# A change to a kernel

A Trainium2 kernel in raw Bass. Each change is traced through the code before it is run; then its result is given, and at the end why.

## The inputs

From the reference program:

~~~python
kernel_name = 'mk_flamingo_gated_d1_seqx_r8_191c3a'
~~~

The reference program's inputs, by name, type and shape:

~~~text
x: float32 [64, 128, 128]
ctx_1024: float32 [64, 77, 128]
g_xattn: float32 [1]
g_ffn: float32 [1]
L0_xattn_wq: float32 [128, 128]
L0_xattn_wk: float32 [128, 128]
L0_xattn_wv: float32 [128, 128]
L0_ffn_Wr: float32 [128, 8]
L0_ffn_br: float32 [8]
L0_ffn_W1: float32 [8, 128, 256]
L0_ffn_b1: float32 [8, 256]
L0_ffn_W2: float32 [8, 256, 128]
L0_ffn_b2: float32 [8, 128]
~~~

## The kernel

This version passes the check below. Parts that the changes do not touch are left out, as marked.

~~~python
from contextlib import ExitStack
import concourse.bass as bass
from concourse import mybir
ALU = mybir.AluOpType
ACT = mybir.ActivationFunctionType
AXIS_X = mybir.AxisListType.X
F32 = mybir.dt.float32
BF16 = mybir.dt.bfloat16
U32 = mybir.dt.uint32
I32 = mybir.dt.int32
EPS = 1e-5
CHUNKS = (12, 12, 12, 12, 8)
DENSE = 8
MAX_LAG = 8
SCORE_LAG = 13
OUT_LAG = 14
ROUTER_LAG = 20
def upper(ap):
    return ap.bitcast(BF16).rearrange("p (n t) -> p n t", t=2)[:, :, 1]
def clip(n, top):
    return max(0, min(n, top))
def flamingo_kernel(nc, x, ctx_t, g_xattn, g_ffn, w_att_t, w_router, b_router, w1, b1, w2, b2, out):
    B, S, D = x.shape
    NG, _, KEYS4 = ctx_t.shape
    NB = B // NG
    KEYS = KEYS4 // NB
    HEADS, DEPTH = 16, D // 16
    PER = 4
    HG = HEADS // PER
    ROWS = 128 // PER
    E = w_router.shape[1]
    HID = w1.shape[1] // E
    HC = HID // 128
    VW = DEPTH + 1
    WIDE = NB * S
    SCALE = 1.0 / float(DEPTH) ** 0.5
    assert S == 128 and D == 128 and NB == 4 and E == 8
    NC = len(CHUNKS)
    SEQ0 = [sum(CHUNKS[:c]) for c in range(NC)]
    QUADS = [(2 * n + 8) // 4 for n in CHUNKS]
    TILES = [4 * q for q in QUADS]
    QUAD0 = [sum(QUADS[:c]) for c in range(NC)]
    NQ = sum(QUADS)
    NMAX, TMAX = max(CHUNKS), max(TILES)
    SB, G0 = sum(CHUNKS), sum(CHUNKS) // NB
    assert SB + DENSE == B and all(n % NB == 0 for n in CHUNKS) and DENSE == 2 * NB
    CHUNK_OF = [c for c, n in enumerate(CHUNKS + (DENSE,)) for _ in range(n)]
    SEQ0.append(SB)
    CHUNK_OF_QUAD = [c for c in range(NC) for _ in range(QUADS[c])]
    LAST_ATT = B + OUT_LAG
    ROUTED = [SEQ0[c] + CHUNKS[c] - NB + ROUTER_LAG for c in range(NC)]
    RANKED = [t + 2 for t in ROUTED]
    PLACED = [t + 5 for t in ROUTED]
    SCATTER_AT, QUAD_AT, ADD_AT = [], [], []
    t = 0
    while len(ADD_AT) < SB:
        late = t >= LAST_ATT
        for _ in range(2):
            last = QUAD0[CHUNK_OF[len(ADD_AT)]] + QUADS[CHUNK_OF[len(ADD_AT)]] - 1 if len(ADD_AT) < SB else NQ
            if len(SCATTER_AT) < SB and PLACED[CHUNK_OF[len(SCATTER_AT)]] < t:
                SCATTER_AT.append(t)
            elif len(QUAD_AT) > last and QUAD_AT[last] + 3 <= t:
                ADD_AT.append(t)
        if len(QUAD_AT) < NQ and t not in RANKED:
            c = CHUNK_OF_QUAD[len(QUAD_AT)]
            whole = SEQ0[c] + CHUNKS[c]
            if len(SCATTER_AT) >= whole and SCATTER_AT[whole - 1] + (2 if late else 4) <= t:
                QUAD_AT.append(t)
        t += 1
    GATHERED = [ADD_AT[b // NB * NB + NB - 1] for b in range(SB)]
    SUM_AT = [GATHERED[b] + (2 if GATHERED[b] >= LAST_ATT else 4 + b % NB // 2) for b in range(SB)]
    assert SUM_AT == sorted(SUM_AT)
    GATED_ALL = B - NB + ROUTER_LAG
    DENSE_AT = []
    t = GATED_ALL + 1
    while len(DENSE_AT) < DENSE // NB * E:
        DENSE_AT.append(t)
        t += 2 if t < QUAD_AT[-1] else 1
    STORE_AT = [SUM_AT[NB * g + NB - 1] + 2 for g in range(G0)] + [DENSE_AT[E - 1] + 2, DENSE_AT[2 * E - 1] + 2]
    SLOTS = max(STORE_AT) + 1
    with ExitStack() as stack:
        def sb(name, shape, dt=F32):
            return stack.enter_context(nc.sbuf_tensor(name, shape, dt))
        def sem(name):
            return stack.enter_context(nc.semaphore(name))
        ident = sb("ident", [128, 128])
        ident_b = sb("ident_b", [128, 128], BF16)
        w_att = sb("w_att", [128, 3 * D])
        wq_sb, wk_sb, wv_sb = w_att[:, 0:D], w_att[:, D:2 * D], w_att[:, 2 * D:3 * D]
        w1_sb = sb("w1_sb", [128, E * HID])
        w1_lo = sb("w1_lo", [128, E * HID], BF16)
        w2_sb = sb("w2_sb", [128, E * HC * D])
        wr_sb = sb("wr_sb", [128, E])
        br_sb = sb("br_sb", [128, E])
        b1_cols = sb("b1_cols", [128, E * HC])
        b2_split = sb("b2_split", [96, E * HID], BF16)
        ones_b = sb("ones_b", [96, 128], BF16)
        gates_in = sb("gates_in", [128, 2])
        tanh_g = sb("tanh_g", [128, 2])
        power = sb("power", [128, NB])
        zeros_b = sb("zeros_b", [128, WIDE], BF16)
        ones_k = sb("ones_k", [2 * PER, HG * KEYS4], BF16)
        ones_sq = sb("ones_sq", [128, 128], BF16)
        before_b = sb("before_b", [128, 128], BF16)
        countdown = sb("countdown", [128, E])
        upto = sb("upto", [128, E, E])
        upto_one = sb("upto_one", [128, E, E])
        tile_rows = sb("tile_rows", [128, NMAX])
        tile_no = sb("tile_no", [128, TMAX])
        xs_all = sb("xs_all", [128, B, D])
        ctx_in = [sb(f"ctx_in{i}", [128, KEYS4]) for i in range(2)]
        stats1 = sb("stats1", [128, 6])
        mv1 = [sb(f"mv1_{i}", [128, NB, 2]) for i in range(2)]
        ve1 = [sb(f"ve1_{i}", [128, NB]) for i in range(2)]
        rstd1 = [sb(f"rstd1_{i}", [128, NB]) for i in range(2)]
        xn1 = sb("xn1", [128, NB, D])
        xT1 = sb("xT1", [128, WIDE])
        q_hl = [sb(f"q_hl{i}", [128, 2, WIDE], BF16) for i in range(2)]
        k_hl = [sb(f"k_hl{i}", [128, 2, KEYS4], BF16) for i in range(2)]
        v_cols = [sb(f"v_cols{i}", [KEYS, NB, HEADS, VW]) for i in range(3)]
        q_st = [sb(f"q_st{i}", [128, HG, WIDE], BF16) for i in range(3)]
        k_st = [sb(f"k_st{i}", [128, HG, NB, PER, KEYS], BF16) for i in range(3)]
        neg_max = sb("neg_max", [128, 2, PER, HG, NB // 2])
        nm_hl = sb("nm_hl", [128, PER, 2, HG * NB // 2], BF16)
        nmT = sb("nmT", [128 // 2, S], BF16)
        probs = [sb(f"probs{h}", [KEYS, PER * S]) for h in range(HG)]
        oT = sb("oT", [128, HG * S])
        o_rden = sb("o_rden", [128, HEADS])
        o_norm = sb("o_norm", [128, HEADS, DEPTH])
        stats2 = sb("stats2", [128, 6])
        mv2 = [sb(f"mv2_{i}", [128, NB, 2]) for i in range(2)]
        ve2 = [sb(f"ve2_{i}", [128, NB]) for i in range(2)]
        rstd2 = [sb(f"rstd2_{i}", [128, NB]) for i in range(2)]
        xn2 = sb("xn2", [128, NB, D])
        xT2 = sb("xT2", [128, WIDE])
        rows = [sb(f"rows{i}", [128, NMAX, 2 * D], BF16) for i in range(2)]
        logits = sb("logits", [128, NMAX, E])
        best = [sb(f"best{k}", [128, NMAX]) for k in range(2)]
        is_best = [sb(f"is_best{k}", [128, NMAX, E]) for k in range(2)]
        ranked = [sb(f"ranked{k}", [128, NMAX, E]) for k in range(2)]
        rank_no = [sb(f"rank_no{k}", [128, NMAX]) for k in range(2)]
        chosen = [sb(f"chosen{k}", [128, NMAX, E]) for k in range(2)]
        masked = sb("masked", [128, NMAX, E])
        both = sb("both", [128, NMAX + 1, E], BF16)
        gap = sb("gap", [128, NMAX])
        gap_exp = sb("gap_exp", [128, NMAX])
        gap_one = sb("gap_one", [128, NMAX])
        gap_inv = sb("gap_inv", [128, NMAX])
        gate = [[sb(f"gate{k}_{i}", [128, NMAX]) for i in range(5)] for k in range(2)]
        gate_all = sb("gate_all", [128, DENSE, E])
        more_rows = sb("more_rows", [128, E, NMAX])
        n_tiles = sb("n_tiles", [128, E])
        tile_end_parts = sb("tile_end_parts", [128, E, E])
        tile_end = sb("tile_end", [128, E])
        row0 = sb("row0", [128, E])
        place = sb("place", [128, NMAX, E])
        placed = [sb(f"placed{k}", [128, NMAX, E]) for k in range(2)]
        at_f = [sb(f"at_f{k}", [128, NMAX]) for k in range(2)]
        at = [[sb(f"at{k}_{i}", [128, NMAX], U32) for i in range(4)] for k in range(2)]
        past = sb("past", [128, TMAX, E])
        past_sum = sb("past_sum", [128, TMAX])
        tile_w = [sb(f"tile_w{i}", [128, TMAX], I32) for i in range(2)]
        tile_b = [sb(f"tile_b{i}", [128, TMAX], I32) for i in range(2)]
        xsT = [sb(f"xsT{i}", [128, 2, 512], BF16) for i in range(3)]
        hidden = sb("hidden", [128, 4, 2, HC, 128])
        ys = [sb(f"ys{i}", [128, 4, D]) for i in range(2)]
        back = [sb(f"back{k}", [128, 16, D]) for k in range(2)]
        dense_rows = q_hl
        dense_hidden = [q_st[i][:].rearrange("p h n -> p (h n)").bitcast(F32).rearrange("p (m n) -> p m n", m=HC)
                        for i in range(2)]
        q_dram = [nc.dram_tensor(f"q_dram{i}", [128, 4, WIDE], BF16).ap() for i in range(2)]
        k_dram = [nc.dram_tensor(f"k_dram{i}", [ROWS, 4, HG, KEYS4], BF16).ap() for i in range(2)]
        nm_dram = [nc.dram_tensor(f"nm_dram{i}", [128 // 2, S], BF16).ap() for i in range(2)]
        xs_dram = [nc.dram_tensor(f"xs_dram{i}", [TMAX * 128, 2 * D], BF16).ap() for i in range(2)]
        ys_dram = [nc.dram_tensor(f"ys_dram{i}", [TMAX * 128, D], F32).ap() for i in range(2)]
        flat = "p a b -> p (a b)"
        b2_rows, b2_rest = (back[k][:].rearrange(flat)[0:96, 0:E * D] for k in range(2))
        def bank(name):
            return stack.enter_context(nc.psum_tensor(name, [128, 512], F32))
        max_bank = bank("max_scores")
        score_bank = [bank("scores0"), bank("scores1")]
        oT_bank = bank("bank_oT")
        o_bank = bank("o")
        group_bank = bank("group")
        hidden_bank = bank("hidden_p")
        y_bank = bank("y")
        router_out = slice(PER * KEYS, PER * KEYS + NB * E)
        def per(name, n):
            return [sem(f"{name}{i}") for i in range(n)]
        s_wa, s_gin, s_w = sem("attention_weights_loaded"), sem("gates_loaded"), sem("expert_weights_loaded")
        s_bias = sem("biases_loaded")
        s_b1c = sem("b1_columns_loaded")
        s_const = sem("constant_planes_stored")
        s_zeros, s_ones = sem("zeros_made"), sem("ones_of_k_made")
        s_dhi, s_dlo, s_drelu, s_dsum = (sem("dense_" + n) for n in ("rows_hi", "rows_lo", "hidden_made", "output_added"))
        s_gall = sem("gates_of_all_experts_step")
        p_dhid, p_dy = sem("pe_dense_hidden"), sem("pe_dense_y")
        s_x = per("x_loaded", NG)
        s_ctx = per("ctx_loaded", 2)
        s_qw, s_kw, s_nw = per("q_stored", 2), per("k_stored", 2), per("max_stored", 2)
        s_qst, s_kst = per("q_stacked", 3), per("k_stacked", 3)
        s_nst = [per("first_max_stacked", 3), per("second_max_stacked", 3)]
        s_clear = per("rows_of_tiles_cleared", 2)
        s_scat = per("rows_scattered", NC)
        s_xs = per("tiles_loaded", 3)
        s_yst = per("outputs_stored", 2)
        s_back = per("outputs_gathered", NG)
        s_out = sem("result_stored")
        s_power, s_ident0, s_ident, s_fill = sem("power_filled"), sem("ident_cleared"), sem("ident_made"), sem("constants_made")
        s_ozero, s_kzero0, s_kzero = sem("bank_oT_cleared"), sem("first_k_stack_cleared"), sem("k_stacks_cleared")
        s_wlo, s_b2s = sem("w1_lo_made"), sem("b2_split_step")
        s_tanh = sem("tanh_made")
        s_bn1, s_mv1, s_ve1, s_rstd1, s_xn1 = (sem(n + "1_made") for n in ("stats", "mean_var", "var_eps", "rstd", "xn"))
        s_bn2, s_mv2, s_ve2, s_rstd2, s_xn2 = (sem(n + "2_made") for n in ("stats", "mean_var", "var_eps", "rstd", "xn"))
        s_xT1, s_qhi, s_qlo, s_khi, s_klo, s_v = (sem(n + "_made") for n in ("xT1", "q_hi", "q_lo", "k_hi", "k_lo", "v"))
        s_max, s_nm, s_nmT = sem("max_made"), sem("max_halves_made"), sem("max_turned")
        s_exp, s_oT, s_rden, s_onorm, s_x1 = (sem(n + "_made") for n in ("exp", "oT", "o_rden", "o_norm", "x1"))
        s_xT2, s_rhi, s_rlo, s_logit = (sem(n + "_made") for n in ("xT2", "rows_hi", "rows_lo", "logits"))
        s_rt, s_gexp, s_place = sem("routing_step"), sem("gap_exp_made"), sem("places_of_experts_made")
        s_relu, s_ys, s_half, s_sum = sem("hidden_made"), sem("ys_made"), sem("first_output_added"), sem("second_output_added")
        p_k, p_xT1, p_q, p_v, p_nm = (sem("pe_" + n) for n in ("k", "xT1", "q", "v", "max_turned"))
        p_max, p_st, p_pv, p_oT = (sem("pe_" + n) for n in ("max_scores", "scores", "values", "o_turned"))
        p_xT2, p_rt, p_rank, p_hid, p_y = (sem("pe_" + n) for n in ("xT2", "router", "ranks", "hidden", "y"))
        CHOSEN, BOTH, GATED, ROUTE = 12, 14, 18, 33
        FILLS = 12
        SIZES = CHUNKS + (DENSE,)
        def active(s):
            return 0 <= s < B
        def group_on(g):
            return 0 <= g < NG
        def place_of(b):
            c = CHUNK_OF[b]
            return c, b - SEQ0[c]
        def quads_at(s):
            return [q for q in range(NQ) if QUAD_AT[q] == s]
        def quads_before(s):
            return len([q for q in range(NQ) if QUAD_AT[q] < s])
        def ranks_before(s):
            return len([c for c in range(NC) if RANKED[c] < s])
        def max_to(b, h):
            return (max_bank, score_bank[0], score_bank[1], y_bank)[h] if b < NB else max_bank
        def dense_before(s):
            return len([n for n in range(len(DENSE_AT)) if DENSE_AT[n] < s])
        def two_banks(q):
            return QUAD_AT[q] >= GATED_ALL
        def dense_at(s):
            return [n for n in range(len(DENSE_AT)) if DENSE_AT[n] == s]
        def slots(slot):
            for t in range(SLOTS):
                slot(t)
        block = stack.enter_context(nc.Block())
        @block.sync
        def _(sp):
            x_g = x.rearrange("(g i) s d -> g s i d", i=NB)
            out_g = out.rearrange("(g i) s d -> g s i d", i=NB)
            def load_x(g):
                sp.dma_start(xs_all[:, NB * g:NB * (g + 1), :], x_g[g]).then_inc(s_x[g], 16)
            def load_ctx(g):
                if g >= 2:
                    sp.wait_ge(p_v, g - 1)
                sp.dma_start(ctx_in[g % 2][:], ctx_t[g]).then_inc(s_ctx[g % 2], 16)
            def store_k(g):
                sp.wait_ge(s_klo, g + 1)
                if g >= 2:
                    sp.wait_ge(s_kst[(g - 2) % 3], 16 * PER * ((g - 2) // 3 + 1))
                for t, half in ((0, 0), (2, 0), (1, 1)):
                    sp.dma_start(k_dram[g % 2][:, t, :, :].rearrange("p h n -> h p n"), k_hl[g % 2][:, half, :]
                                 ).then_inc(s_kw[g % 2], 16)
            def stack_k(g):
                sp.wait_ge(s_kw[g % 2], 48 * (g // 2 + 1))
                if g >= 3:
                    sp.wait_ge(p_st, HG * NB * (g - 2))
                if g < 3:
                    if g == 0:
                        sp.wait_ge(s_kzero0, 1)
                    else:
                        sp.wait_ge(s_kzero, g)
                    sp.wait_ge(s_const, 96)
                planes = k_dram[g % 2].rearrange("p t h (i k) -> (p t) (h i) k", i=NB)
# ... lines 280 to 282 left out
            def store_q(g):
                sp.wait_ge(s_qlo, g + 1)
                if g >= 2:
                    sp.wait_ge(s_qst[(g - 2) % 3], 16 * ((g - 2) // 3 + 1))
                sp.dma_start(q_dram[g % 2][:, 0:2, :], q_hl[g % 2][:, 0:1, :].to_broadcast(
                    [128, 2, WIDE])).then_inc(s_qw[g % 2], 16)
                sp.dma_start(q_dram[g % 2][:, 2, :], q_hl[g % 2][:, 1, :]).then_inc(s_qw[g % 2], 16)
            def stack_q(g):
                sp.wait_ge(s_qw[g % 2], 32 * (g // 2 + 1))
                if g >= 3:
                    sp.wait_ge(p_st, HG * NB * (g - 2))
                sp.dma_start(q_st[g % 3][:], q_dram[g % 2].rearrange("(h p) t n -> (p t) h n", h=HG)
                             ).then_inc(s_qst[g % 3], 16)
            def store_max(g, half):
                sp.wait_ge(s_nmT, 2 * g + half + 1)
                sp.dma_start(nm_dram[half], nmT[:]).then_inc(s_nw[half], 16)
            def stack_max(g, half):
                sp.wait_ge(s_nw[half], 16 * (g + 1))
                sp.dma_start(q_st[g % 3][3::16, :, half * 2 * S:(half + 1) * 2 * S],
                             nm_dram[half].rearrange("(a h i) q -> a h (i q)", a=2 * PER, h=HG)).then_inc(s_nst[half][g % 3], 16)
            def load_tiles(q):
                c = CHUNK_OF_QUAD[q]
                sp.wait_ge(s_scat[c], 32 * CHUNKS[c])
                if q >= 3:
                    sp.wait_ge(p_hid, 2 * (q - 2))
                first = 512 * (q - QUAD0[c])
                for h in range(2):
                    sp.dma_start(xsT[q % 3][:, h, :], xs_dram[c % 2][first:first + 512, h * D:(h + 1) * D],
                                 transpose=True).then_inc(s_xs[q % 3], 16)
            def store_out(g):
                if g < G0:
                    sp.wait_ge(s_sum, NB * (g + 1))
                else:
                    sp.wait_ge(s_dsum, NB * E * (g - G0 + 1))
                sp.dma_start(out_g[g], xs_all[:, NB * g:NB * (g + 1), :]).then_inc(s_out, 16)
            def slot(t):
# ... lines 319 to 339 left out
                for g in range(NG):
                    if t == STORE_AT[g]:
                        store_out(g)
                for q in quads_at(t + 1):
# ... lines 344 to 352 left out
        def _(pe):
            mm = nc.tensor.matmul
            def seq_cut(b, width):
                return slice((b % NB) * width, (b % NB + 1) * width)
            def project_k(g):
                pe.wait_ge(s_ctx[g % 2], 16 * (g // 2 + 1))
                if g >= 4:
                    pe.wait_ge(s_xT2, clip(g - 3, NG))
                elif g >= 1:
                    pe.wait_ge(s_v, g)
                mm(group_bank[:, 0:KEYS4], wk_sb, ctx_in[g % 2][:], start=True, stop=True).then_inc(p_k, 1)
            def turn_x1(g):
                pe.wait_ge(s_klo, g + 1)
                pe.wait_ge(s_xn1, NB * (g + 1))
                for i in range(NB):
                    last = nc.tensor.transpose(group_bank[:, i * S:(i + 1) * S], xn1[:, i, :], ident[:])
                last.then_inc(p_xT1, 1)
            def project_q(g):
                pe.wait_ge(s_xT1, g + 1)
                mm(group_bank[:], wq_sb, xT1[:], start=True, stop=True).then_inc(p_q, 1)
            def project_v(g):
                pe.wait_ge(s_qlo, g + 1)
                for i in range(NB):
                    last = mm(group_bank[0:KEYS, i * D:(i + 1) * D], ctx_in[g % 2][:, i * KEYS:(i + 1) * KEYS], wv_sb,
                              start=True, stop=True, skip_group_check=True)
                last.then_inc(p_v, 1)
            def turn_x2(g):
                pe.wait_ge(s_v, clip(g + 4, NG))
                if g + 4 > NG:
                    pe.wait_ge(s_xT2, g)
                pe.wait_ge(s_xn2, NB * (g + 1))
                for i in range(NB):
                    last = nc.tensor.transpose(group_bank[:, i * S:(i + 1) * S], xn2[:, i, :], ident[:])
                last.then_inc(p_xT2, 1)
# ... lines 387 to 399 left out
            def turn_max(g, half):
                pe.wait_ge(s_nm, 2 * (2 * g + half + 1))
                b = NB * (g + 2) + 2 * half + 1 - OUT_LAG
                if active(b):
                    pe.wait_ge(s_onorm, b + 1)
                nc.tensor.transpose(o_bank[:].bitcast(BF16)[0:64, 0:S], nm_hl[:].rearrange("p j t c -> p (j t c)"),
                                    ident_b[:]).then_inc(p_nm, 1)
            def scores(b, h):
                g = b // NB
                if b % NB == 0 and h == 0:
                    pe.wait_ge(s_nst[0][g % 3], 16 * (g // 3 + 1))
                if b % NB == 2 and h == 0:
                    pe.wait_ge(s_nst[1][g % 3], 16 * (g // 3 + 1))
                if HG * b + h >= 2:
                    pe.wait_ge(s_exp, HG * b + h - 1)
                for j in range(PER):
                    last = mm(score_bank[h % 2][0:KEYS, j * S:(j + 1) * S], k_st[g % 3][:, h, b % NB, j, :],
                              q_st[g % 3][:, h, seq_cut(b, S)], start=True, stop=True, skip_group_check=True)
                last.then_inc(p_st, 1)
# ... lines 419 to 431 left out
            def turn_o(b, t):
                pe.wait_ge(s_oT, b + 1)
                if t % NB == 0 and group_on(t // NB - 3):
                    pe.wait_ge(s_nmT, 2 * (t // NB - 2))
                if t % NB == 2 and group_on(t // NB - 2):
                    pe.wait_ge(s_nmT, 2 * (t // NB - 2) + 1)
                if b:
                    pe.wait_ge(s_onorm, b)
                for h in range(HG):
                    last = nc.tensor.transpose(o_bank[:, h * S:(h + 1) * S], oT[:, h * S:(h + 1) * S], ident[:])
                last.then_inc(p_oT, 1)
            def route(g, t):
                if g == 0:
                    pe.wait_ge(s_bias, 16 * 3)
                pe.wait_ge(s_max, clip(HG * (t - MAX_LAG) + 2, HG * B))
                if g:
                    pe.wait_ge(s_logit, g)
                pe.wait_ge(s_xT2, g + 1)
                for i in range(NB):
                    last = mm(max_bank[:, router_out][:, i * E:(i + 1) * E], xT2[:, i * S:(i + 1) * S], wr_sb[:],
                              start=True, stop=True, skip_group_check=True)
                last.then_inc(p_rt, 1)
            def ranks(c):
                n = CHUNKS[c]
                pe.wait_ge(s_rt, ROUTE * c + BOTH)
                if quads_before(RANKED[c]):
                    pe.wait_ge(s_ys, quads_before(RANKED[c]))
                o = y_bank[:, 0:(n + 1) * E]
                mm(o, before_b[:], both[:, 0:n + 1, :].rearrange("p n e -> p (n e)"), start=True, stop=False,
                   skip_group_check=True)
                for k in range(n):
                    last = mm(o[:, (k + 1) * E:], ones_sq[:], both[:, k:k + 1, :].to_broadcast([128, n - k, E]),
                              start=False, stop=(k == n - 1), skip_group_check=True)
                last.then_inc(p_rank, 1)
            held = {}
            def name_weights(q):
                c = CHUNK_OF_QUAD[q]
                at_tile = 4 * (q - QUAD0[c])
                if at_tile == 0:
                    pe.wait_ge(s_rt, ROUTE * (c + 1))
                _, held[q] = nc.values_load_multi_w_load_instructions(
                    tile_w[c % 2][0:1, at_tile:at_tile + 4], engines=[mybir.EngineType.PE], min_val=0,
                    max_val=(E - 1) * HID, skip_runtime_bounds_check_because="DVE clamps the expert's number to 0..7")
# ... lines 475 to 515 left out
            def dense_units(n):
                g, e = G0 + n // E, n % E
                if n == 0:
                    pe.wait_ge(s_exp, HG * B)
# ... lines 520 to 613 left out
        def _(act):
            copy = nc.scalar.copy
            def clear_k(i):
                copy(k_st[i][:].rearrange("p h i j k -> p (h i) (j k)"), zeros_b[:, None, 0:KEYS4].to_broadcast(
                    [128, HG * NB, KEYS4])).then_inc(s_kzero, 1)
            def turned_max(g, half):
                k = 2 * g + half
                act.wait_ge(p_nm, k + 1)
                if k:
                    act.wait_ge(s_nw[(k - 1) % 2], 16 * ((k - 1) // 2 + 1))
                copy(nmT[:], o_bank[:].bitcast(BF16)[0:64, 0:S]).then_inc(s_nmT, 1)
            def output_rows(b):
                act.wait_ge(p_pv, HG * (b + 1))
                if b:
                    act.wait_ge(p_oT, b)
                copy(oT[:], oT_bank[:]).then_inc(s_oT, 1)
            def exp_scores(b, h):
                act.wait_ge(p_st, HG * b + h + 1)
                if b:
                    act.wait_ge(p_pv, HG * (b - 1) + h + 1)
                nc.scalar.activation(probs[h][:], score_bank[h % 2][0:KEYS, :], ACT.Exp, scale=SCALE).then_inc(s_exp, 1)
            def k_high(g):
                act.wait_ge(p_k, g + 1)
                if g >= 2:
                    act.wait_ge(s_kw[g % 2], 48 * (g // 2))
                copy(k_hl[g % 2][:, 0, :], group_bank[:, 0:KEYS4]).then_inc(s_khi, 1)
            def q_high(g):
                act.wait_ge(p_q, g + 1)
                if g >= 2:
                    act.wait_ge(s_qw[g % 2], 32 * (g // 2))
                copy(q_hl[g % 2][:, 0, :], group_bank[:]).then_inc(s_qhi, 1)
            def turned_x1(g):
                act.wait_ge(p_xT1, g + 1)
                if g:
                    act.wait_ge(p_q, g)
                copy(xT1[:], group_bank[:]).then_inc(s_xT1, 1)
            def v_columns(g):
                act.wait_ge(p_v, g + 1)
                if g == 0:
                    act.wait_ge(s_fill, FILLS)
                if g >= 3:
                    act.wait_ge(p_pv, HG * NB * (g - 2))
                copy(v_cols[g % 3][:, :, :, 0:DEPTH], group_bank[0:KEYS, :].rearrange(
                    "p (i h d) -> p i h d", i=NB, h=HEADS)).then_inc(s_v, 1)
            def turned_x2(g):
                act.wait_ge(p_xT2, g + 1)
                if g:
                    act.wait_ge(p_rt, g)
                copy(xT2[:], group_bank[:]).then_inc(s_xT2, 1)
            def rows_high(g):
                c, i = place_of(NB * g)
                act.wait_ge(s_xn2, NB * (g + 1))
                if i == 0 and c < 2:
                    act.wait_ge(s_b2s, 5)
                if i == 0 and c >= 2:
                    act.wait_ge(s_scat[c - 2], 32 * CHUNKS[c - 2])
                copy(rows[c % 2][:, i:i + NB, 0:D], xn2[:]).then_inc(s_rhi, 1)
            held = {}
            def name_biases(q):
                c = CHUNK_OF_QUAD[q]
                at_tile = 4 * (q - QUAD0[c])
                if at_tile == 0:
                    act.wait_ge(s_rt, ROUTE * (c + 1))
                if q == 0:
                    act.wait_ge(s_b1c, 16)
                _, held[q] = nc.values_load_multi_w_load_instructions(
                    tile_b[c % 2][0:1, at_tile:at_tile + 4], engines=[mybir.EngineType.Activation], min_val=0,
                    max_val=(E - 1) * HC, skip_runtime_bounds_check_because="DVE clamps the expert's number to 0..7")
# ... lines 682 to 694 left out
            def outputs(q):
                act.wait_ge(p_y, q + 1)
                if q >= 2:
                    act.wait_ge(s_yst[q % 2], 16 * (q // 2))
                copy(ys[q % 2][:].rearrange("p t d -> p (t d)"), y_bank[:]).then_inc(s_ys, 1)
            def store_y(q):
                c = CHUNK_OF_QUAD[q]
                act.wait_ge(s_ys, q + 1)
                if q == QUAD0[c] and c >= 2:
                    for g in range(SEQ0[c - 2] // NB, SEQ0[c - 1] // NB):
                        act.wait_ge(s_back[g], 16 * 2 * NB)
                first = 512 * (q - QUAD0[c])
                act.dma_start(ys_dram[c % 2][first:first + 512, :].rearrange(
                    "(t p) w -> p t w", p=128), ys[q % 2][:]).then_inc(s_yst[q % 2], 16)
            def gap_exponent(c):
                n = SIZES[c]
                act.wait_ge(s_rt, ROUTE * c + CHOSEN)
                nc.scalar.activation(gap_exp[:, 0:n], gap[:, 0:n], ACT.Exp).then_inc(s_gexp, 1)
            def b2_part(k):
                halves = b2_split[:].rearrange("p (e t d) -> p e t d", e=E, t=2)[:, :, 0, :]
                r = slice(32 * k, 32 * k + 1)
                part = (upper(b2_rows[r, :]), upper(b2_rest[r, :]), b2_rows[r, :])[k]
                act.wait_ge(s_fill, FILLS)
                act.wait_ge(s_b2s, 2)
                copy(halves[r], part.rearrange("p (e d) -> p e d", e=E)).then_inc(s_b2s, 1)
            def dense_rows_high(g):
                act.wait_ge(s_xT2, g + 1)
                act.wait_ge(s_qw[g % 2], 32 * (NG // 2))
                copy(dense_rows[g % 2][:, 0, :], xT2[:]).then_inc(s_dhi, 1)
            def dense_relu(n):
                for m in range(HC):
                    j = (n % E) * HC + m
                    act.wait_ge(p_dhid, HC * n + m + 1)
                    if n >= 2:
                        act.wait_ge(p_dy, n - 1)
                    if n == 0 and m == 0:
                        act.wait_ge(s_b1c, 16)
                    nc.scalar.activation(dense_hidden[n % 2][:, m, :], score_bank[m][:], ACT.Relu,
                                         bias=b1_cols[:, j:j + 1]).then_inc(s_drelu, 1)
            def slot(t):
# ... lines 735 to 789 left out
                if r == 3 and group_on(u - 4):
                    if u - 4 < G0:
                        rows_high(u - 4)
                    turned_x2(u - 4)
                    if u - 4 >= G0:
                        dense_rows_high(u - 4)
                for c in range(NC):
                    if t == ROUTED[c] + 1:
                        gap_exponent(c)
                if t == GATED_ALL:
                    gap_exponent(NC)
            act.wait_ge(s_zeros, 1)
# ... lines 802 to 819 left out
        def _(dve):
            V = nc.vector
            def stats1_of(b):
                dve.wait_ge(s_x[b // NB], 16)
                if b:
                    dve.wait_ge(s_mv1, b)
                V.bn_stats(stats1[:], xs_all[:, b, :]).then_inc(s_bn1, 1)
            def mean_var1(b):
                g, i = b // NB, b % NB
                dve.wait_ge(s_bn1, b + 1)
                if i == 0 and g >= 2:
                    dve.wait_ge(s_xn1, NB * (g - 1))
                V.bn_aggr(mv1[g % 2][:, i, :], stats1[:]).then_inc(s_mv1, 1)
            def var_eps1(g):
                dve.wait_ge(s_mv1, NB * (g + 1))
                if g >= 2:
                    dve.wait_ge(s_rstd1, g - 1)
                V.tensor_scalar_add(ve1[g % 2][:], mv1[g % 2][:, :, 1], EPS).then_inc(s_ve1, 1)
            def normed1(g):
                dve.wait_ge(s_rstd1, g + 1)
                if g:
                    dve.wait_ge(p_xT1, g)
                for i in range(NB):
                    V.tensor_scalar(xn1[:, i, :], xs_all[:, NB * g + i, :], mv1[g % 2][:, i, 0:1],
                                    rstd1[g % 2][:, i:i + 1], ALU.subtract, ALU.mult).then_inc(s_xn1, 1)
            def stats2_of(b):
                dve.wait_ge(s_x1, b + 1)
                if b:
                    dve.wait_ge(s_mv2, b)
                V.bn_stats(stats2[:], xs_all[:, b, :]).then_inc(s_bn2, 1)
            def mean_var2(b):
                g, i = b // NB, b % NB
                dve.wait_ge(s_bn2, b + 1)
                if i == 0 and g >= 2:
                    dve.wait_ge(s_xn2, NB * (g - 1))
                V.bn_aggr(mv2[g % 2][:, i, :], stats2[:]).then_inc(s_mv2, 1)
            def var_eps2(g):
                dve.wait_ge(s_mv2, NB * (g + 1))
                if g >= 2:
                    dve.wait_ge(s_rstd2, g - 1)
                V.tensor_scalar_add(ve2[g % 2][:], mv2[g % 2][:, :, 1], EPS).then_inc(s_ve2, 1)
            def normed2(g):
                dve.wait_ge(s_rstd2, g + 1)
                if g:
                    dve.wait_ge(p_xT2, g)
                    dve.wait_ge(s_rlo, clip(g, G0))
                for i in range(NB):
                    V.tensor_scalar(xn2[:, i, :], xs_all[:, NB * g + i, :], mv2[g % 2][:, i, 0:1],
                                    rstd2[g % 2][:, i:i + 1], ALU.subtract, ALU.mult).then_inc(s_xn2, 1)
            def rows_low(g):
                c, i = place_of(NB * g)
                dve.wait_ge(s_rhi, g + 1)
                V.tensor_tensor(rows[c % 2][:, i:i + NB, D:2 * D], xn2[:], rows[c % 2][:, i:i + NB, 0:D],
                                ALU.subtract).then_inc(s_rlo, 1)
            def k_low(g):
                dve.wait_ge(s_khi, g + 1)
                V.tensor_tensor(k_hl[g % 2][:, 1, :], group_bank[:, 0:KEYS4], k_hl[g % 2][:, 0, :],
                                ALU.subtract).then_inc(s_klo, 1)
            def q_low(g):
                dve.wait_ge(s_qhi, g + 1)
                V.tensor_tensor(q_hl[g % 2][:, 1, :], group_bank[:], q_hl[g % 2][:, 0, :],
                                ALU.subtract).then_inc(s_qlo, 1)
            def head_max(b, h):
                g, i = b // NB, b % NB
                dve.wait_ge(p_max, HG * b + h + 1)
                if i % 2 == 0 and h == 0 and g:
                    dve.wait_ge(s_nm, 2 * (2 * g - 1 + i // 2))
                V.tensor_reduce(neg_max[:, i // 2, :, h, i % 2], max_to(b, h)[:, 0:PER * KEYS].rearrange(
                    "p (j k) -> p j k", j=PER), AXIS_X, ALU.max, negate=True).then_inc(s_max, 1)
            def max_halves(g, half):
                maxes = neg_max[:, half].rearrange("p j h i -> p (j h i)")
                hi = upper(maxes).rearrange("p (j c) -> p j c", j=PER)
                dve.wait_ge(s_max, HG * (NB * g + 2 * half + 2))
                if 2 * g + half:
                    dve.wait_ge(p_nm, 2 * g + half)
                V.tensor_copy(nm_hl[:, :, 0, :], hi).then_inc(s_nm, 1)
                V.tensor_tensor(nm_hl[:, :, 1, :], maxes.rearrange("p (j c) -> p j c", j=PER), hi,
                                ALU.subtract).then_inc(s_nm, 1)
            def heads_normed(b):
                heads = o_bank[:].rearrange("p (h v) -> p h v", h=HEADS)
                dve.wait_ge(p_oT, b + 1)
                if b:
                    dve.wait_ge(s_onorm, b)
                V.reciprocal(o_rden[:], heads[:, :, DEPTH]).then_inc(s_rden, 1)
                dve.wait_ge(s_rden, b + 1)
                if b:
                    dve.wait_ge(s_x1, b)
                V.tensor_tensor(o_norm[:], heads[:, :, 0:DEPTH], o_rden[:].unsqueeze(2).to_broadcast(
                    [128, HEADS, DEPTH]), ALU.mult).then_inc(s_onorm, 1)
            def add_attention(b):
                if b == 0:
                    dve.wait_ge(s_tanh, 1)
                dve.wait_ge(s_xn1, NB * (b // NB + 1))
                dve.wait_ge(s_onorm, b + 1)
                V.scalar_tensor_tensor(out=xs_all[:, b, :], in0=o_norm[:].rearrange("p h d -> p (h d)"),
                                       scalar=tanh_g[:, 0:1], in1=xs_all[:, b, :], op0=ALU.mult,
                                       op1=ALU.add).then_inc(s_x1, 1)
            def make_logits(g):
                c, i = place_of(NB * g)
                dve.wait_ge(p_rt, g + 1)
                if i == 0 and c:
                    dve.wait_ge(s_rt, ROUTE * (c - 1) + 6)
                V.tensor_tensor(logits[:, i:i + NB, :], max_bank[:, router_out].rearrange("p (i e) -> p i e", i=NB),
                                br_sb[:, None, :].to_broadcast([128, NB, E]), ALU.add).then_inc(s_logit, 1)
            def choose(c, k):
# ... lines 925 to 930 left out
                if r:
                    dve.wait_ge(s_rt, r)
                V.tensor_reduce(best[k][:, 0:n], values, AXIS_X, ALU.max).then_inc(s_rt, 1)
                dve.wait_ge(s_rt, r + 1)
                V.tensor_tensor(is_best[k][:, 0:n, :], values, best[k][:, 0:n].unsqueeze(2).to_broadcast(cube),
# ... lines 936 to 939 left out
                dve.wait_ge(s_rt, r + 3)
                V.tensor_reduce(rank_no[k][:, 0:n], ranked[k][:, 0:n, :], AXIS_X, ALU.max).then_inc(s_rt, 1)
                dve.wait_ge(s_rt, r + 4)
                V.tensor_tensor(chosen[k][:, 0:n, :], ranked[k][:, 0:n, :],
# ... lines 944 to 950 left out
            def choose_both(c):
                n, r = CHUNKS[c], ROUTE * c + CHOSEN
                if c:
                    dve.wait_ge(p_rank, c)
                V.memset(both[:, n, :], 0.0).then_inc(s_rt, 1)
                dve.wait_ge(s_rt, r + 1)
                V.tensor_tensor(both[:, 0:n, :], chosen[0][:, 0:n, :], chosen[1][:, 0:n, :], ALU.add).then_inc(s_rt, 1)
# ... lines 958 to 970 left out
            def gates_of_all():
                first, second = (gate[k][NC % 5][:, 0:DENSE].unsqueeze(2).to_broadcast([128, DENSE, E]) for k in range(2))
                dve.wait_ge(s_rt, ROUTE * NC + CHOSEN + 4)
                V.tensor_tensor(placed[0][:, 0:DENSE, :], chosen[0][:, 0:DENSE, :], first, ALU.mult).then_inc(s_gall, 1)
                V.tensor_tensor(placed[1][:, 0:DENSE, :], chosen[1][:, 0:DENSE, :], second, ALU.mult).then_inc(s_gall, 1)
                dve.wait_ge(s_gall, 2)
                V.tensor_tensor(gate_all[:], placed[0][:, 0:DENSE, :], placed[1][:, 0:DENSE, :], ALU.add).then_inc(s_gall, 1)
            def dense_rows_low(g):
                dve.wait_ge(s_dhi, g - G0 + 1)
                V.tensor_tensor(dense_rows[g % 2][:, 1, :], xT2[:], dense_rows[g % 2][:, 0, :],
                                ALU.subtract).then_inc(s_dlo, 1)
            def dense_add(n):
                g, e = G0 + n // E, n % E
                y = (oT_bank, o_bank)[n % 2]
                dve.wait_ge(p_dy, n + 1)
# ... lines 986 to 991 left out
                for i in range(NB):
                    to = xs_all[:, NB * g + i, :]
                    V.scalar_tensor_tensor(out=to, in0=y[:, i * D:(i + 1) * D],
                                           scalar=gate_all[:, NB * g + i - SB, e:e + 1], in1=to, op0=ALU.mult,
                                           op1=ALU.add).then_inc(s_dsum, 1)
            def count_tiles(c):
                n, r = CHUNKS[c], ROUTE * c + GATED
                ranks = y_bank[:, 0:(n + 1) * E].rearrange("p (n e) -> p n e", e=E)
                dve.wait_ge(p_rank, c + 1)
# ... lines 1001 to 1016 left out
            def find_places(c, k):
                n, r = CHUNKS[c], ROUTE * c + GATED + 5 + 3 * k
                if k == 0:
                    dve.wait_ge(s_place, c + 1)
                V.tensor_tensor(placed[k][:, 0:n, :], chosen[k][:, 0:n, :], place[:, 0:n, :], ALU.mult).then_inc(s_rt, 1)
                dve.wait_ge(s_rt, r + 1)
                V.tensor_reduce(at_f[k][:, 0:n], placed[k][:, 0:n, :], AXIS_X, ALU.add).then_inc(s_rt, 1)
                dve.wait_ge(s_rt, r + 2)
                if c >= 4:
                    for g in range(SEQ0[c - 4] // NB, SEQ0[c - 3] // NB):
                        dve.wait_ge(s_back[g], 16 * 2 * NB)
                V.tensor_copy(at[k][c % 4][:, 0:n], at_f[k][:, 0:n]).then_inc(s_rt, 1)
# ... lines 1029 to 1043 left out
            def add_experts(b):
                g = b // NB
                c, i = place_of(b)
                to = xs_all[:, b, :]
                dve.wait_ge(s_back[g], 16 * 2 * NB)
                dve.wait_ge(s_rt, ROUTE * c + GATED)
                V.scalar_tensor_tensor(out=to, in0=back[0][:, b % 16, :], scalar=gate[0][c % 5][:, i:i + 1], in1=to,
                                       op0=ALU.mult, op1=ALU.add).then_inc(s_half, 1)
                dve.wait_ge(s_half, b + 1)
                V.scalar_tensor_tensor(out=to, in0=back[1][:, b % 16, :], scalar=gate[1][c % 5][:, i:i + 1], in1=to,
                                       op0=ALU.mult, op1=ALU.add).then_inc(s_sum, 1)
            def split_experts(part):
                half = slice(part * (E * HID // 2), (part + 1) * (E * HID // 2))
                dve.wait_ge(s_w, 16 * 8)
                V.tensor_tensor(w1_lo[:, half], w1_sb[:, half], upper(w1_sb[:])[:, half],
                                ALU.subtract).then_inc(s_wlo, 1)
# ... lines 1060 to 1074 left out
            def slot(t):
# ... lines 1076 to 1081 left out
                if active(mx):
                    head_max(mx, 0)
                if r == 0 and 0 <= u - 5 < G0:
                    rows_low(u - 5)
                if r == 0 and G0 <= u - 5 < NG:
                    dense_rows_low(u - 5)
                if active(t):
# ... lines 1089 to 1103 left out
                if active(ob):
                    add_attention(ob)
                    stats2_of(ob)
                for b in range(SB):
                    if SUM_AT[b] == t:
                        add_experts(b)
                for n in dense_at(t - 1):
# ... lines 1111 to 1123 left out
                for c in range(NC):
                    if ROUTED[c] <= t <= PLACED[c]:
                        routing_step(c, t - ROUTED[c])
                if t == GATED_ALL:
                    choose(NC, 0)
                    choose(NC, 1)
# ... lines 1130 to 1135 left out
        def _(pool):
            G = nc.gpsimd
            def rstd1_of(g):
                pool.wait_ge(s_ve1, g + 1)
                if g >= 2:
                    pool.wait_ge(s_xn1, NB * (g - 1))
                G.tensor_tensor(rstd1[g % 2][:], ve1[g % 2][:], power[:], ALU.pow).then_inc(s_rstd1, 1)
            def rstd2_of(g):
                pool.wait_ge(s_ve2, g + 1)
                if g >= 2:
                    pool.wait_ge(s_xn2, NB * (g - 1))
                G.tensor_tensor(rstd2[g % 2][:], ve2[g % 2][:], power[:], ALU.pow).then_inc(s_rstd2, 1)
# ... lines 1148 to 1165 left out
            def scatter(b, n):
                c, i = place_of(b)
                if i == 0:
                    if c < 2:
                        pool.wait_ge(s_clear[c], 16 * 8)
                    pool.wait_ge(s_rt, ROUTE * (c + 1))
                    pool.wait_ge(s_rlo, (SEQ0[c] + CHUNKS[c]) // NB)
                    if c >= 2:
                        for q in range(QUAD0[c - 1] - 3, QUAD0[c - 1]):
# ... lines 1175 to 1195 left out
            def split_bias(of, rest, done):
                pool.wait_ge(s_bias, 16 * 3)
                G.tensor_tensor(rest, of, upper(of), ALU.subtract).then_inc(done, 1)
                pool.wait_ge(done, 1)
                G.tensor_tensor(of[64:96], rest[64:96], upper(rest[64:96]), ALU.subtract).then_inc(done, 1)
                pool.wait_ge(done, 2)
            def slot(t):
# ... lines 1203 to 1209 left out
                n = 0
                for b in range(SB):
                    if SCATTER_AT[b] == t:
                        scatter(b, n)
                        n += 1
                for b in range(SB):
                    if ADD_AT[b] == t:
                        gather(b, n)
# ... lines 1218 to 1246 left out
def kernel(x, ctx_1024, g_xattn, g_ffn, L0_xattn_wq, L0_xattn_wk, L0_xattn_wv, L0_ffn_Wr, L0_ffn_br,
# ... lines 1248 to 1253 left out
    B, K, D = ctx.shape
    E, _, H = np.asarray(L0_ffn_W1).shape
# ... lines 1256 to 1269 left out
    aps = [nc.dram_tensor(k, v.shape, mybir.dt.from_np(v.dtype), kind="ExternalInput").ap()
           for k, v in arrays.items()]
    out = nc.dram_tensor("out", x.shape, F32, kind="ExternalOutput").ap()
# ... lines 1273 to 1276 left out
~~~

## The check

Each version is built for the chip and then run in the instruction-level simulator with its race detector on. The run must end, and the outputs must be finite and agree with the reference within bounds. A version can fail by a data race, a semaphore race, a deadlock, NaN or inf, wrong values, a read of memory that it has not written, or a refusal by the build. The simulator fills memory that was never written with NaN and refuses most reads of bytes that still belong to an earlier tile.

## Change 1, to the kernel above

~~~diff
--- before.py
+++ after.py
@@ -9,8 +9,8 @@
 U32 = mybir.dt.uint32
 I32 = mybir.dt.int32
 EPS = 1e-5
-CHUNKS = (12, 12, 12, 12, 8)
-DENSE = 8
+CHUNKS = (12, 12, 12, 12, 12)
+DENSE = 4
 MAX_LAG = 8
 SCORE_LAG = 13
 OUT_LAG = 14
@@ -43,7 +43,7 @@
     NQ = sum(QUADS)
     NMAX, TMAX = max(CHUNKS), max(TILES)
     SB, G0 = sum(CHUNKS), sum(CHUNKS) // NB
-    assert SB + DENSE == B and all(n % NB == 0 for n in CHUNKS) and DENSE == 2 * NB
+    assert SB + DENSE == B and all(n % NB == 0 for n in CHUNKS) and DENSE % NB == 0
     CHUNK_OF = [c for c, n in enumerate(CHUNKS + (DENSE,)) for _ in range(n)]
     SEQ0.append(SB)
     CHUNK_OF_QUAD = [c for c in range(NC) for _ in range(QUADS[c])]
@@ -69,14 +69,14 @@
         t += 1
     GATHERED = [ADD_AT[b // NB * NB + NB - 1] for b in range(SB)]
     SUM_AT = [GATHERED[b] + (2 if GATHERED[b] >= LAST_ATT else 4 + b % NB // 2) for b in range(SB)]
-    assert SUM_AT == sorted(SUM_AT)
+    SUM_AT = [max(SUM_AT[:b + 1]) for b in range(SB)]
     GATED_ALL = B - NB + ROUTER_LAG
     DENSE_AT = []
     t = GATED_ALL + 1
     while len(DENSE_AT) < DENSE // NB * E:
         DENSE_AT.append(t)
         t += 2 if t < QUAD_AT[-1] else 1
-    STORE_AT = [SUM_AT[NB * g + NB - 1] + 2 for g in range(G0)] + [DENSE_AT[E - 1] + 2, DENSE_AT[2 * E - 1] + 2]
+    STORE_AT = [SUM_AT[NB * g + NB - 1] + 2 for g in range(G0)] + [DENSE_AT[E * i - 1] + 2 for i in range(1, DENSE // NB + 1)]
     SLOTS = max(STORE_AT) + 1
     with ExitStack() as stack:
         def sb(name, shape, dt=F32):
~~~

### Trace

1. Hunks in order.
 - `CHUNKS` and `DENSE`: the last chunk goes from 8 to 12 sequences and the dense part from 8 to 4. This touches `SEQ0`, `QUADS`, `SB`, `G0`, `ROUTED`, `gate_all` and every wait formed from them.
 - The assert now takes `DENSE % NB == 0`.
 - The sortedness assert on `SUM_AT` becomes a running maximum.
 - `STORE_AT` gets one entry per dense group.

2. Constants with B = 64, NG = 16. SB = 60 and G0 = 15. QUADS is (2*12+8)//4 = 8 for each chunk, so NQ = 40 (was 38). NMAX = 12 and TMAX = 32 are unchanged, and `gate_all` shrinks, so SBUF does not grow. `DENSE_AT` has 8 entries and `STORE_AT` 15 + 1 = 16, which matches `for g in range(NG)`. The asserts hold: 60 + 4 = 64 and 4 % 4 = 0.

3. Does the running maximum break the sums? It only delays a sum. `add_experts` waits `s_back[g]` at 16*2*NB, and `SUM_AT` stays monotone, so `s_half` at b + 1 is met in order. Chunk 3's groups end at g = 11 and chunk 4 has g = 12..14. `store_out(14)` waits `s_sum` 60, and 60 sums are issued. Closed. The reuse wait of `back` lies in `gather`, which is left out.

4. Dense group: g = 15 alone. `rows_high(14)` writes rows[0][:, 8:12], inside NMAX. `dense_rows_high(15)` waits `s_qw[1]` at 32*8 = 256; `q_hl[1]` serves the eight odd groups at 32 each, so 256 is reached. `dense_rows_low(15)` waits `s_dhi` 1. `store_out(15)` waits `s_dsum` 4*8*1 = 32, and eight `dense_add` calls give 4 each. `gate_all` index NB*15 + i - 60 = 0..3 fits. `normed2(15)` waits `s_rlo` clip(15, 15) = 15; `rows_high(14)` stands in slot 75 and `rows_low(14)` in slot 76, and neither needs xn2 of group 15. Closed.

5. Slots of the routing. `ROUTED[c] = SEQ0[c] + CHUNKS[c] - NB + ROUTER_LAG`: 28, 40, 52, 64, and for c = 4 now 48 + 12 - 4 + 20 = 76 (was 72). `RANKED[4]` = 78 and `PLACED[4]` = 81 (was 77). `GATED_ALL = B - NB + ROUTER_LAG` stays 80. Before, chunk 4's last step, in slot 77, preceded slot 80. Now step 5 of chunk 4, in slot 81, follows it.

6. What does VectorE issue around there? Its slot has `if ROUTED[c] <= t <= PLACED[c]: routing_step(c, t - ROUTED[c])`, then `if t == GATED_ALL: choose(NC, 0); choose(NC, 1)`. The order is slot 80: routing_step(4, 4), choose(5, 0), choose(5, 1); slot 81: routing_step(4, 5).

7. What does choose(5, 0) wait for? The printed lines are `if r: dve.wait_ge(s_rt, r)` and later r + 1, r + 3, r + 4. The definition of r is left out, but CHOSEN = 12 for two calls makes six increments each. `make_logits` waits ROUTE*(c-1) + 6, and `gates_of_all` waits ROUTE*NC + CHOSEN + 4. For NC = 5 the base is then 33*5 = 165.

8. How far is `s_rt` at that point? A full chunk must give 33: 18 to GATED, 5 in `count_tiles`, 6 in `find_places` (start GATED + 5 + 3k), and 4 more to 33. `scatter`, `name_weights` and `name_biases` all await ROUTE*(c+1), and the scatter schedule demands `PLACED[c] < t`, so that count is likely complete only after step 5. The body of `routing_step` is left out. If step 5 carries any increment, as its inclusive bound and PLACED indicate, `s_rt` is below 165 when choose(5, 0) waits. A step 5 that held only the last four would leave 132 + 29 = 161.

9. Can another engine raise it? Every printed increment of `s_rt` is on `nc.vector`. The VectorE stream is in order, so routing_step(4, 5) sits behind the wait it would satisfy: VectorE waits for 165 for ever. ScalarE at `gap_exponent(NC)` (waiting 165 + 12) and Pool at `scatter` for chunk 4 then wait as well.

10. Remaining places. `make_logits(15)` takes c = 5, i = 0 and waits 33*4 + 6 = 138, passed by choose(4, 0) in the earlier routing steps. `find_places(4, k)` waits `s_back[0..2]`, whose gathers are scheduled long before slot 80. `gate[k][NC % 5]` is slot 0, last read by chunk 0's sums. None of these fails earlier.

11. Weighing: the stall of steps 6 to 9 does not depend on timing, since it follows from issue order on one queue. It escapes only if the unseen step 5 adds nothing to `s_rt`. No race or wrong value is found ahead of it. The forecast is a deadlock on `s_rt` at slot 80.

Verdict before the run: it deadlocks (chance of passing: 8 in 100).

### Result

The version deadlocked.

~~~text
DeadlockException: Deadlock detected!
simulate(): machine quiescent with 18 timeline(s) still parked — deadlock:
  core 0 I-15467: parked on SemWait { wait: SyncWait { sync_type: semaphore, id: 218, ant_name: Some("routing_step"), wait_mode: sem_ge_imm, wait_value: Some(177), wait_reg: None }, receive_overhead_ns: 8 }
  core 0 I-19254: parked on SemWait { wait: SyncWait { sync_type: semaphore, id: 218, ant_name: Some("routing_step"), wait_mode: sem_ge_imm, wait_value: Some(165), wait_reg: None }, receive_overhead_ns: 7 }
[cut]
~~~

## Trying a fix

Steps 5 to 9 found it. On `routing_step`, 177 is 165 + CHOSEN, awaited by `gap_exponent(NC)`; 165 fits `choose(5, 0)`, though the cut message names no engine. `GATED_ALL` must reach `PLACED[-1]`, 81; moving this one constant keeps VectorE, ScalarE and dense slots together.

~~~diff
--- before.py
+++ after.py
@@ -71,5 +71,5 @@
     SUM_AT = [GATHERED[b] + (2 if GATHERED[b] >= LAST_ATT else 4 + b % NB // 2) for b in range(SB)]
     SUM_AT = [max(SUM_AT[:b + 1]) for b in range(SB)]
-    GATED_ALL = B - NB + ROUTER_LAG
+    GATED_ALL = max(B - NB + ROUTER_LAG, PLACED[-1])
     DENSE_AT = []
     t = GATED_ALL + 1
~~~

In slot 81 VectorE issues `routing_step(4, 5)` before `choose(5, 0)`, so 165 can be reached and ScalarE's 177 follows. The dense units start at slot 82, and `two_banks` turns true at 81 instead of 80; its bank waits are left out, which is the main risk. No space or semaphore total changes. A second fault from the longer last chunk may still show, but the printed waits stay ordered. Chance of passing: 77 in 100.

The patched version passed the check.

The pass confirms that `GATED_ALL` at 81 is late enough, since the `routing_step` loop stands before `choose(NC, 0)` in a slot; the patched version was not run on a chip. It cures the fault. It keeps the whole change, and `DENSE_AT` starts at 82 instead of 81. The `two_banks` waits rest on left-out lines.

## Why change 1 failed

The Trainium skill's page "PSUM — Partial Sum Buffer" states that the queues of ScalarE, VectorE and GpSimdE are strict FIFO. It follows that a wait cannot be met by a later instruction of its own queue.

Before the change `PLACED[4]` was 77, below `GATED_ALL` at 80, so every routing step of the chunks was issued before the dense choice. A chip would hang too (not run).

The trace in hindsight. The forecast was right. Steps 5 to 9 decided it: slot 80 against slot 81, the base 165, and the single VectorE queue.

Steps 7 and 8 rested on left-out lines, the definition of r in `choose` and the body of `routing_step`. The printed counts carried them, and the deadlock followed by the pass of the patched version bears out that step 5 of `routing_step` raises `s_rt`. The slots 75 and 76 in step 4 and the early gathers in step 10 rest on left-out lines or on a schedule that the trace did not compute. The patched version keeps the running maximum of `SUM_AT`, and its pass is consistent with step 3.

To carry over. When chunk sizes change in a slot schedule with a cumulative semaphore count, recompute every slot constant and check that work whose wait assumes all chunks are done is issued after the last chunk's last increment on the same in-order queue.
